# Decoder block: causal self-attention, low-rank cross-attention, expert MLP, three layer norms

A Trainium2 kernel in raw Bass, and a series of changes to it. Each change is traced through the code, then its result is given.

Five engine programs run side by side and are ordered by semaphores alone: SP issues loads and stores, Pool splits weights into high and low parts and adds the rotary products, Act copies and exponentiates, DVE does softmax and residual arithmetic, and PE multiplies, often in three passes over high and low parts. The first phase is a software pipeline over 8 head pairs of 16 units each, in which `step` runs the stages QK to ADD at offsets 8 to 0, with a static prologue, a `Fori` over 7 pairs and a static last pair. The second phase, `cross`, runs cross-attention once per batch with a `Fori` over 7 batches and a static eighth. The third, `mlp`, runs 17 chunks of gate, up and down matmuls for each of 4 token groups. Eight PSUM banks and SBUF buffers of a few slots are reused behind semaphore waits, some on a count that the last reader raises and some on a later count that follows from it.

## The inputs

The reference program's inputs, by name, type and shape:

~~~text
x: float32 [8, 256, 256]
ctx_2048: float32 [8, 64, 256]
itok_BxS_0_1023: int32 [8, 256]
L0_attn_W_Q: float32 [16, 256, 128]
L0_attn_b_Q: float32 [16, 128]
L0_attn_W_K: float32 [16, 256, 128]
L0_attn_b_K: float32 [16, 128]
L0_attn_W_V: float32 [16, 256, 128]
L0_attn_b_V: float32 [16, 128]
L0_attn_W_O: float32 [16, 128, 256]
L0_attn_b_O: float32 [256]
L0_xattn_W_kvc: float32 [256, 64]
L0_xattn_W_dq: float32 [256, 96]
L0_xattn_W_uq: float32 [96, 2048]
L0_xattn_W_qr: float32 [96, 1024]
L0_xattn_W_uk: float32 [64, 2048]
L0_xattn_W_kr: float32 [64, 64]
L0_xattn_W_uv: float32 [64, 2048]
L0_xattn_W_o: float32 [2048, 256]
L0_ffn_router_w: float32 [8, 256]
L0_ffn_w_gate: float32 [8, 256, 176]
L0_ffn_w_up: float32 [8, 256, 176]
L0_ffn_w_down: float32 [8, 176, 256]
L0_ffn_sw_gate: float32 [256, 704]
L0_ffn_sw_up: float32 [256, 704]
L0_ffn_sw_down: float32 [704, 256]
L0_ffn_shared_gate_w: float32 [256]
~~~

## The kernel

This version passes the check below. Parts that the changes do not touch are left out, as marked.

~~~python
from contextlib import ExitStack
import numpy as np
import concourse.bass as bass
from concourse import mybir
ALU = mybir.AluOpType
ACT = mybir.ActivationFunctionType
F32 = mybir.dt.float32
F32R = mybir.dt.float32r
BF16 = mybir.dt.bfloat16
I32 = mybir.dt.int32
AX_X = mybir.AxisListType.X
P = 128
B, T, D = 8, 256, 256
KC = D // P
TT = T // P
NT = B * TT
H, HD = 16, 128
PAIRS = H // 2
UNITS = 2 * B
KT, KVC, QC, R = 64, 64, 96, 64
LOOKBACK = 8
E, I, SI = 8, 176, 704
GATES = E + 1
CH = -(-(E * I + SI) // P)
LAST = E * I + SI - (CH - 1) * P
GT = 512
GROUPS = B * T // GT
GTT = GT // P
RING = 6
BIG = 1e30
XSCALE = float(1.0 / np.sqrt(HD + R).astype(np.float32))
EPS = 1e-5
NEG = -1e30
def build(nc, t, out):
    ctx = ExitStack()
    with ctx:
        def sb(name, shape, dt=F32, where=ctx):
            return where.enter_context(nc.sbuf_tensor(name, shape, dt))
        def sem(name):
            return ctx.enter_context(nc.semaphore(name))
        bank = [ctx.enter_context(nc.psum_tensor(f"bank{i}", [P, 512], F32)) for i in range(8)]
# ... lines 42 to 72 left out
        KP = sb("KP", [QC, B, H, KT], where=p2)
        krT = sb("krT", [P, B, KT], where=p2)
        pen = sb("pen", [P, NT, KT], where=p2)
        RB = sb("RB", [P, 2 * KT], where=p2)
# ... lines 77 to 92 left out
        AT = sb("AT", [KVC, H, QC], where=p2pre)
# ... lines 94 to 100 left out
        VO = sb("VO", [P, PAIRS, D], where=p2loop)
# ... lines 102 to 125 left out
        V = sb("V", [P, B, TT, 2 * HD], where=p1)
# ... lines 127 to 170 left out
        A_BANKS, KP_BANKS = (0, 1, 3, 4), (2, 0, 1, 3)
# ... lines 172 to 174 left out
        bias_in = sem("bias_in")
        qkraw_in = [sem(f"qkraw_in{i}") for i in range(2)]
        vraw_in = sem("vraw_in")
        oraw_in = sem("oraw_in")
        out_done = sem("out_done")
        consts = sem("consts")
        eps_set = sem("eps_set")
        passed_act, passed_pool, passed_pe, passed_dve = (sem("passed_" + e) for e in ("act", "pool", "pe", "dve"))
        xh_ready = sem("xh_ready")
        xl_ready = sem("xl_ready")
        y_init = sem("y_init")
        w_hi = sem("w_hi")
        wqk_ready = sem("wqk_ready")
        wv_ready = sem("wv_ready")
        wo_ready = sem("wo_ready")
# ... lines 190 to 276 left out
        e_done = sem("e_done")
        pt_cp = sem("pt_cp")
        f_done = sem("f_done")
        y2_done = sem("y2_done")
        QK, ROT, SC, NORM, TR, PV, ZLO, WO, ADD = 8, 7, 6, 5, 4, 3, 2, 1, 0
        def attention(eng, step):
            for s in range(-QK, 0):
                step(0, 0, s, 0, UNITS)
            with eng.Fori(0, PAIRS - 1) as pair:
                base = pair * UNITS
                for s in range(UNITS):
                    step(base, pair, s, 0, 2 * UNITS)
            for s in range(UNITS):
                step((PAIRS - 1) * UNITS, PAIRS - 1, s, 0, UNITS)
        def where(k):
            return k // UNITS, k % UNITS // B, k % B
        LN_GROUP = 512 // D
        def phase_one_over(eng):
            eng.wait_ge(wo_done, PAIRS * B + 8)
            eng.wait_ge(yadd_done, PAIRS * B + 1)
            eng.wait_ge(rope_done, PAIRS * UNITS)
            eng.wait_ge(zh_done, PAIRS * UNITS)
        def ln_act_std(act, n):
            act.wait_ge(mv_done, NT * (n + 1))
            act.activation(ln_std[:, :], ln_mv[:, :, 1], ACT.Sqrt, bias=eps_t[:, 0:1]).then_inc(std_done, 1)
        def ln_act_hi(act, n):
            for g in range(B):
                act.wait_ge(xt_done, B * n + g + 1)
                act.activation(xh[:, :, g * T:(g + 1) * T], ln_bank[g % 2][:, :], ACT.Copy).then_inc(xth_done, 1)
        def ln_dve_normalise(dve, n):
            dve.wait_ge(std_done, n + 1)
            dve.reciprocal(ln_rstd[:, :], ln_std[:, :]).then_inc(rstd_done, 1)
            dve.wait_ge(rstd_done, n + 1)
            for i in range(NT):
                dve.tensor_scalar(y[:, i, :], y[:, i, :], ln_mv[:, i, 0:1], ln_rstd[:, i:i + 1], ALU.subtract,
                                  ALU.mult).then_inc(xn_done, 1)
        def ln_dve_lo(dve, n):
            for g in range(B):
                dve.wait_ge(xth_done, B * n + g + 1)
                cols = slice(g * T, (g + 1) * T)
                dve.tensor_tensor(xl[:, :, cols], ln_bank[g % 2][:, :], xh[:, :, cols].bitcast(F32),
                                  ALU.subtract).then_inc(xtl_done, 1)
# ... lines 319 to 328 left out
        XW = [(wukT[:, :, :], "wukT"), (wuqT[:, :, :], "wuqT"), (wuvT[:, :, :], "wuvT"), (wox[:, :, :], "wox"),
              (ctxT[:, :, :], "ctxT"), (wkvc[:, :, :], "wkvc"), (wkr[:, :, :], "wkr"), (wdq[:, :, :], "wdq"),
              (seg_i[:, :], "seg"), (keys[:, :], "keys"), (xcosK[:, :], "xcosK"), (xsinK[:, :], "xsinK")]
        def cross(eng, prologue, body):
            prologue()
            with eng.Fori(0, B - 1) as b:
                body(b, True)
            body(B - 1, False)
        R_STEPS = 24
        def phase_two_over(eng):
            eng.wait_ge(f_done, NT)
            eng.wait_ge(y2_done, NT + 2)
            eng.wait_ge(pt_cp, 2 * NT + 2)
        UP = 2
        def mlp(eng, step, end):
            for s in range(-UP, 0):
                step(0, 0, s, 0, CH)
            for s in range(CH):
                step(0, 0, s, 0, 2 * CH)
            end(0)
            with eng.Fori(1, GROUPS - 1) as g:
                for s in range(CH):
                    step(g * CH, g, s, 0, 2 * CH)
                end(g)
            for s in range(CH):
                step((GROUPS - 1) * CH, GROUPS - 1, s, 0, CH)
            end(GROUPS - 1)
        def rows(c):
            return P if c % CH < CH - 1 else LAST
        def reuse(eng, sem_, base, k):
            if isinstance(base, int) and base + k < 2 and k < CH:
                return
            eng.wait_ge(sem_, base + (k if k % CH == 0 else k - 1))
        block = ctx.enter_context(nc.Block())
        @block.sync
        def _(sp):
            for j in range(4):
                cols = slice(j * 2 * T, (j + 1) * 2 * T)
                sp.dma_start(xraw[:, :, cols], t["xT"][:, :, cols]).then_inc(x_in[j], 16)
                if j == 0:
                    sp.dma_start(qkraw[0][:, :, :], t["wqk"][0]).then_inc(qkraw_in[0], 16)
                    sp.dma_start(cosT[:, :, :], t["cos"]).then_inc(cst_in, 16)
                    sp.dma_start(sinT[:, :, :], t["sin"]).then_inc(cst_in, 16)
                    sp.dma_start(vraw[:, :, :], t["wv"][0]).then_inc(vraw_in, 16)
                    sp.dma_start(qkraw[1][:, :, :], t["wqk"][1]).then_inc(qkraw_in[1], 16)
            sp.dma_start(oraw[:, :, :], t["wo"][0]).then_inc(oraw_in, 16)
            sp.dma_start(y[:, :, :], t["x"]).then_inc(y_in, 16)
            for dst, name in XW:
                sp.dma_start(dst, t[name]).then_inc(xw_in, 16)
            with sp.Fori(0, PAIRS - 1) as pair:
                sp.wait_ge(wqk_ready, pair * 2 + 1)
                sp.dma_start(qkraw[0][:, :, :], t["wqk"][pair * 2 + 2]).then_inc(qkraw_in[0], 16)
                sp.wait_ge(wv_ready, pair + 1)
                sp.dma_start(vraw[:, :, :], t["wv"][pair + 1]).then_inc(vraw_in, 16)
                sp.wait_ge(wqk_ready, pair * 2 + 2)
                sp.dma_start(qkraw[1][:, :, :], t["wqk"][pair * 2 + 3]).then_inc(qkraw_in[1], 16)
                sp.wait_ge(wo_ready, pair + 1)
                sp.dma_start(oraw[:, :, :], t["wo"][pair + 1]).then_inc(oraw_in, 16)
            phase_one_over(sp)
            sp.dma_start(wqr[:, :, :, :], t["wqr"]).then_inc(wqr_in, 16)
            sp.dma_start(xcosQ[:, :], t["xcosQ"]).then_inc(table_in, 16)
            sp.dma_start(xsinQ[:, :], t["xsinQ"]).then_inc(table_in, 16)
            sp.wait_ge(qr_ready, 1)
            sp.wait_ge(a_done, 1)
            for c in range(CH):
                if c >= RING:
                    sp.wait_ge(wg_ready, c - RING + 1)
                sp.dma_start(guraw[:, c % RING, :, :, :], t["wgu"][c]).then_inc(raw_in[c % RING], 16)
                sp.dma_start(dnraw[0:rows(c), c % RING, :], t["wdn"][c, 0:rows(c), :]).then_inc(raw_in[c % RING], 16)
                if c == RING - 1:
                    phase_two_over(sp)
                    sp.dma_start(rwraw[:, :, :], t["rw"]).then_inc(misc_in, 16)
                    sp.dma_start(self_[:, :], t["sel"]).then_inc(misc_in, 16)
                    sp.dma_start(enum[:, :], t["enum"]).then_inc(misc_in, 16)
            for g in range(GROUPS):
                sp.wait_ge(xn_done, 2 * NT + (g + 1) * GTT)
                sp.dma_start(out[:, g * GTT:(g + 1) * GTT, :], y[:, g * GTT:(g + 1) * GTT, :]).then_inc(out_done, 16)
            sp.wait_ge(out_done, 16 * GROUPS)
        @block.gpsimd
        def _(pool):
            splits = [0]
            def split(hi, lo, raw, raw_sem, raw_count, number, ready):
                pool.wait_ge(raw_sem, raw_count)
                pool.sem_inc(passed_pool, 1)
                pool.tensor_copy(hi, raw).then_inc(w_hi, 1)
                pool.wait_ge(w_hi, number + 1)
                pool.tensor_tensor(lo, raw, hi.bitcast(F32), ALU.subtract).then_inc(ready, 1)
            def split_qk(hh, pair, number):
                split(wqkh[hh][:, :, :], wqkl[hh][:, :, :], qkraw[hh][:, :, :], qkraw_in[hh],
                      (pair + 1) * 16, number, wqk_ready)
            def split_v(pair, number):
                split(wvh[:, :, :], wvl[:, :, :], vraw[:, :, :], vraw_in, (pair + 1) * 16, number, wv_ready)
            pool.memset(eps_t[:, :], EPS).then_inc(eps_set, 1)
            split_qk(0, 0, 0)
            split_v(0, 1)
            def step(base, pair, s, lo, hi):
                k = s + ROT
                if lo <= k < hi:
                    pool.wait_ge(ropemul_done, base + (k + 1))
                    if not (isinstance(base, int) and base + k < 2):
                        pool.wait_ge(s_done, base + (k - 1))
                    pool.tensor_tensor(qkr[:, k % 2, :, :], rcos[:, k % 2, :, :], rsin[:, k % 2, :, :],
                                       ALU.add).then_inc(rope_done, 1)
                if s == -4:
                    split_qk(1, 0, 2)
                if s == 0:
                    pool.wait_ge(wo_done, pair * B + 8)
                    split(woh[:, :, :], wol[:, :, :], oraw[:, :, :], oraw_in, (pair + 1) * 16, pair * 4 + 3,
                          wo_ready)
                if s == 1 and hi > UNITS:
                    pool.wait_ge(qk_done, base + B)
                    split_qk(0, pair + 1, pair * 4 + 4)
                if s == 3 and hi > UNITS:
                    pool.wait_ge(vmm_done, pair * B + B)
                    split_v(pair + 1, pair * 4 + 5)
                if s == 9 and hi > UNITS:
                    pool.wait_ge(qk_done, base + 2 * B)
                    split_qk(1, pair + 1, pair * 4 + 6)
# ... lines 447 to 475 left out
            def rotary(count):
                for i in range(PAIRS):
                    pool.wait_ge(rq_done, count * PAIRS + (i + 1))
                    pool.tensor_tensor(qrT[:, i, :], rq[:, i % 2, 0, :], rq[:, i % 2, 1, :], ALU.add)\
                        .then_inc(qr_ready, 1)
            def prologue():
                rotary(0)
            def body(b, more):
                if more:
                    pool.wait_ge(c_done, 2 * b + 2)
                    rotary(b + 1)
# ... lines 487 to 505 left out
        def _(act):
# ... lines 507 to 517 left out
            act.wait_ge(cst_in, 80)
            act.activation(identb[:, :], ident[:, :], ACT.Copy).then_inc(consts, 1)
            act.activation(maskb[:, :], maskf[:, :], ACT.Copy).then_inc(consts, 1)
            def step(base, pair, s, lo, hi):
                early = isinstance(base, int) and base == 0
                k = s + QK
                if lo <= k < hi:
                    ahead, hh, b = where(k)
                    act.wait_ge(qk_done, base + (k + 1))
                    if not (early and k < 2):
                        act.wait_ge(ropemul_done, base + (k - 1))
                    act.sem_inc(passed_act, 1)
                    for j in range(2):
                        col = (pair + ahead) * 4 + (2 * hh + j)
                        ins = act.activation(qkb[:, k % 2, j, :], bQK[k % 2][:, j * T:(j + 1) * T], ACT.Identity,
                                             bias=bqk[:, bass.ds(col, 1)])
                    ins.then_inc(qkb_done, 1)
                    if hh == 0:
                        act.wait_ge(vmm_done, (pair + ahead) * B + (b + 1))
                        act.wait_ge(pv_done, base + (ahead * UNITS + b + 1))
                        act.activation(V[:, b, :, :], bVO[:, :], ACT.Copy).then_inc(vcopy_done, 1)
                k = s + SC
                if lo <= k < hi:
                    act.wait_ge(max_done, base + (k + 1))
                    if not (early and k < 4):
                        act.wait_ge(t_done, base + (k - 3))
                    act.activation(prob[:, k % 4, 0:P], bS[k % 2][:, 0:P], ACT.Exp, bias=negmax[:, k % 2, 0:1],
                                   accum_out=psums[:, k % 4, 0:1])
                    act.activation(prob[:, k % 4, P:3 * P], bS[k % 2][:, P:3 * P], ACT.Exp,
                                   bias=negmax[:, k % 2, 1:2], accum_out=psums[:, k % 4, 1:2]).then_inc(exp_done, 1)
                k = s + TR
                if lo <= k < hi:
                    act.wait_ge(t_done, base + (k + 1))
                    act.wait_ge(pv_done, base + (k + 7))
                    act.activation(probT[:, k % 2, :], bT[:, 0:3 * P], ACT.Copy).then_inc(ptc_done, 1)
                k = s + PV
                if lo <= k < hi:
                    ahead, hh, b = where(k)
                    act.wait_ge(pv_done, base + (k + 9))
                    act.wait_ge(wo_done, (pair + ahead) * B + (b + 1))
                    act.sem_inc(passed_act, 1)
                    act.activation(zh[:, hh, b, :], bZ[k % 2][:, 0:T], ACT.Identity,
                                   bias=bv[:, bass.ds((pair + ahead) * 2 + hh, 1)]).then_inc(zh_done, 1)
            attention(act, step)
            phase_one_over(act)
            act.wait_ge(pre_mm, 1)
            act.activation(kvc[:, :], bank[2][:, :], ACT.Copy).then_inc(pre_cp, 1)
# ... lines 565 to 576 left out
            ln_act_hi(act, 0)
            def latent(count):
                act.wait_ge(a_done, count + 1)
                act.activation(qc[:, :], bank[4][0:QC, 0:T], ACT.Copy)
                act.activation(qch[:, :], bank[4][0:QC, 0:T], ACT.Copy).then_inc(qch_done, 1)
            def keys_of(b, count):
                act.sem_inc(passed_act, 1)
                for r in (slice(0, 64), slice(64, P)):
                    act.activation(RB[r, r], krT[r, bass.ds(b, 1), :], ACT.Copy)
                    ins = act.activation(BDh[r, r], kvc[r, bass.ds(b * KT, KT)], ACT.Copy)
                ins.then_inc(bdh_done, 1)
            def exp(b, j):
                act.wait_ge(xsub_done, 2 * b + (j + 1))
                act.activation(xs[:, j, :, :], xs[:, j, :, :], ACT.Exp).then_inc(xexp_done, 1)
            def prologue():
                act.wait_ge(pre_cp, 1)
                act.wait_ge(zero_done, 1)
                act.wait_ge(kr_done, 1)
                keys_of(0, 0)
                latent(0)
            def body(b, more):
                for e in range(4):
                    if e == 2:
                        exp(b, 0)
                    act.wait_ge(vo_mm, 4 * b + (e + 1))
                    act.wait_ge(y2_done, 2 * b + 2)
                    act.activation(VO[:, 2 * e:2 * e + 2, :], bank[4 + e % 2][:, :], ACT.Copy).then_inc(vo_cp, 1)
                if more:
                    act.wait_ge(bd_ready, b + 1)
                    keys_of(b + 1, b + 1)
                    latent(b + 1)
                exp(b, 1)
                for j in range(TT):
                    for half in range(2):
                        act.wait_ge(e_done, 4 * b + (2 * j + half + 1))
                        act.activation(xpT[:, j, 4 * half:4 * half + 4, :], bank[6 + half][:, :], ACT.Copy)\
                            .then_inc(pt_cp, 1)
            cross(act, prologue, body)
            ln_act_std(act, 1)
            ln_act_hi(act, 1)
            phase_two_over(act)
            act.wait_ge(misc_in, 48)
            act.activation(sel[:, :], self_[:, :], ACT.Copy).then_inc(sel_done, 1)
            for g in range(GROUPS):
                act.wait_ge(lgT_mm, g + 1)
# ... lines 622 to 631 left out
            def step(base, g, s, lo, hi):
                k = s + UP
                if lo <= k < hi:
                    b, r = k % CH % 2, rows(k)
                    act.wait_ge(g_done, base + (k + 1))
                    reuse(act, gut_done, base, k)
                    act.activation(act_g[0:r, b, :], bank[b][0:r, :], ACT.Silu).then_inc(silu_done, 1)
                    act.wait_ge(hf_done, base + (k + 1))
                    reuse(act, d_done, base, k)
                    act.activation(hh_[0:r, b, :], hf[0:r, b, :], ACT.Copy).then_inc(hh_done, 1)
                if s == 4 and not (isinstance(g, int) and g == 0):
                    std(g - 1)
            def std(g):
                act.wait_ge(mv_done, 2 * NT + g * GTT + GTT)
                act.sem_inc(passed_act, 1)
                cols = bass.ds(g * GTT, GTT)
                act.activation(ln_std[:, cols], ln_mv[:, cols, 1], ACT.Sqrt, bias=eps_t[:, 0:1]).then_inc(std_done, 1)
            def end(g):
                if isinstance(g, int) and g == GROUPS - 1:
                    std(g)
            mlp(act, step, end)
        @block.vector
        def _(dve):
            for b in range(B):
                dve.wait_ge(xh_ready, b + 1)
                cols = slice(b * T, (b + 1) * T)
                dve.tensor_tensor(xl[:, :, cols], xraw[:, :, cols], xh[:, :, cols].bitcast(F32),
                                  ALU.subtract).then_inc(xl_ready, 1)
            dve.wait_ge(cst_in, 80)
            dve.sem_inc(yadd_done, 1)
            def step(base, pair, s, lo, hi):
                early = isinstance(base, int) and base == 0
                k = s + NORM
                if lo <= k < hi:
                    dve.wait_ge(exp_done, base + (k + 1))
                    dve.reciprocal(prec[:, k % 4, :], psums[:, k % 4, :]).then_inc(rec_done, 1)
                    dve.wait_ge(rec_done, base + (k + 1))
                    dve.tensor_scalar(prob[:, k % 4, 0:P], prob[:, k % 4, 0:P], prec[:, k % 4, 0:1], None, ALU.mult)
                    dve.tensor_scalar(prob[:, k % 4, P:3 * P], prob[:, k % 4, P:3 * P], prec[:, k % 4, 1:2],
                                      None, ALU.mult).then_inc(norm_done, 1)
                k = s + ROT
                if lo <= k < hi:
                    dve.wait_ge(qkb_done, base + (k + 1))
                    if not (early and k < 2):
                        dve.wait_ge(rope_done, base + (k - 1))
                    dve.tensor_tensor(rcos[:, k % 2, :, :], qkb[:, k % 2, :, :], cosT[:, :, :], ALU.mult)
                    dve.tensor_tensor(rsin[0:64, k % 2, :, :], qkb[64:P, k % 2, :, :], sinT[64:P, :, :], ALU.mult)
                    dve.tensor_tensor(rsin[64:P, k % 2, :, :], qkb[0:64, k % 2, :, :], sinT[0:64, :, :],
                                      ALU.mult).then_inc(ropemul_done, 1)
                k = s + ADD
                if lo <= k < hi and where(k)[1] == 1:
                    b = where(k)[2]
                    dve.wait_ge(wo_done, pair * B + (b + 9))
                    if early and b == 0:
                        dve.wait_ge(y_init, NT)
                    dve.wait_ge(yadd_done, pair * B + (b + 1))
                    dve.tensor_tensor(y[:, 2 * b:2 * b + 2, :], bVO[:, :], y[:, 2 * b:2 * b + 2, :],
                                      ALU.add).then_inc(yadd_done, 1)
                k = s + ZLO
                if lo <= k < hi:
                    ahead, hh, b = where(k)
                    dve.wait_ge(zh_done, base + (k + 1))
                    dve.scalar_tensor_tensor(zl[:, hh, b, :], bZ[k % 2][:, 0:T],
                                             bv[:, bass.ds((pair + ahead) * 2 + hh, 1)],
                                             zh[:, hh, b, :].bitcast(F32), ALU.add, ALU.subtract).then_inc(zl_done, 1)
                k = s + SC
                if lo <= k < hi:
                    dve.wait_ge(s_done, base + (k + 1))
                    if not (early and k < 2):
                        dve.wait_ge(exp_done, base + (k - 1))
                    dve.tensor_reduce(negmax[:, k % 2, 0:1], bS[k % 2][:, 0:P], AX_X, ALU.max, negate=True)
                    dve.tensor_reduce(negmax[:, k % 2, 1:2], bS[k % 2][:, P:3 * P], AX_X, ALU.max,
                                      negate=True).then_inc(max_done, 1)
                if s == -1:
                    dve.wait_ge(y_in, 16)
                    for i in range(NT):
                        dve.tensor_tensor(y[:, i, :], y[:, i, :], bo[:, :], ALU.add).then_inc(y_init, 1)
                    dve.wait_ge(y_init, NT)
            attention(dve, step)
            dve.wait_ge(yadd_done, PAIRS * B + 1)
            for i in range(NT):
                dve.bn_stats(ln_stats[:, i, :], y[:, i, :]).then_inc(stat_done, 1)
            for i in range(NT):
                dve.wait_ge(stat_done, i + 1)
                dve.bn_aggr(ln_mv[:, i, :], ln_stats[:, i, :]).then_inc(mv_done, 1)
            ln_dve_normalise(dve, 0)
# ... lines 718 to 726 left out
            ln_dve_lo(dve, 0)
            dve.sem_inc(y2_done, 2)
            def latent(count):
                dve.wait_ge(qch_done, count + 1)
                dve.tensor_tensor(qcl[:, :], bank[4][0:QC, 0:T], qch[:, :].bitcast(F32), ALU.subtract).then_inc(qcl_done, 1)
            def rotary(count):
                for i in range(PAIRS):
                    dve.wait_ge(qr_mm, count * PAIRS + (i + 1))
                    if not (isinstance(count, int) and count * PAIRS + i < 2):
                        dve.wait_ge(qr_ready, count * PAIRS + (i - 1))
                    src = bank[4 + (i + 1) % 2]
                    dve.tensor_tensor(rq[:, i % 2, 0, :], src[:, 0:T], xcosQ[:, :], ALU.mult)
                    dve.tensor_tensor(rq[:, i % 2, 1, :], src[:, T:2 * T], xsinQ[:, :], ALU.mult).then_inc(rq_done, 1)
            def keys_of(b, count):
                dve.wait_ge(bdh_done, count + 1)
                for r in (slice(0, 64), slice(64, P)):
                    ins = dve.tensor_tensor(BDl[r, r], kvc[r, bass.ds(b * KT, KT)], BDh[r, r].bitcast(F32), ALU.subtract)
                ins.then_inc(bd_ready, 1)
            def softmax_in(b, j):
                n = 2 * b + (j + 1)
                dve.wait_ge(c_done, n)
                dve.wait_ge(pt_cp, 4 * b + 2)
                for half in range(2):
                    dve.scalar_tensor_tensor(xs[:, j, 8 * half:8 * half + 8, :],
                                             bank[2 * j + half][:, :].rearrange("p (h k) -> p h k", h=8), XSCALE,
                                             pen[:, bass.ds(2 * b + j, 1), :].broadcast_to([P, 8, KT]),
                                             ALU.mult, ALU.add).then_inc(xs_done, 1)
                dve.wait_ge(xs_done, 4 * b + (2 * j + 2))
                dve.tensor_reduce(xmax[:, j, :], xs[:, j, :, :], AX_X, ALU.max).then_inc(xmax_done, 1)
                dve.wait_ge(xmax_done, n)
                dve.tensor_tensor(xs[:, j, :, :], xs[:, j, :, :], xmax[:, j, :].unsqueeze(2).broadcast_to([P, H, KT]),
                                  ALU.subtract).then_inc(xsub_done, 1)
# ... lines 759 to 767 left out
            def add_stats(b, j):
                n = 2 * b + (j + 1)
                dve.wait_ge(f_done, n)
                rows = y[:, bass.ds(2 * b + j, 1), :]
                dve.tensor_tensor(rows, bank[2 * j][:, 0:D], rows, ALU.add).then_inc(y2_done, 1)
                dve.wait_ge(y2_done, n + 2)
                dve.sem_inc(passed_dve, 1)
                dve.bn_stats(ln_stats[:, j, :], rows).then_inc(stat_done, 1)
                dve.wait_ge(stat_done, NT + n)
                dve.sem_inc(passed_dve, 1)
                dve.bn_aggr(mv_tile[:, j, :], ln_stats[:, j, :]).then_inc(aggr_done, 1)
                dve.wait_ge(aggr_done, n)
                dve.tensor_copy(ln_mv[:, bass.ds(2 * b + j, 1), :], mv_tile[:, j:j + 1, :]).then_inc(mv_done, 1)
            def prologue():
                dve.wait_ge(table_in, 32)
                dve.wait_ge(zero_done, 1)
                keys_of(0, 0)
                latent(0)
                rotary(0)
                dve.wait_ge(pen_step, 5)
# ... lines 788 to 802 left out
            def then(ins):
                count[0] += 1
                ins.then_inc(r_step, 1)
                dve.wait_ge(r_step, count[0])
# ... lines 807 to 838 left out
            def step(base, g, s, lo, hi):
                k = s + UP
                if lo <= k < hi:
                    b, r = k % CH % 2, rows(k)
                    dve.wait_ge(silu_done, base + (k + 1))
                    dve.wait_ge(u_done, base + (k + 1))
                    dve.tensor_tensor(gu_t[0:r, b, :], bank[2 + b][0:r, :], act_g[0:r, b, :], ALU.mult).then_inc(gut_done, 1)
                    dve.wait_ge(gut_done, base + (k + 1))
                    dve.wait_ge(k_done, base + (k + 1))
                    reuse(dve, hh_done, base, k)
                    dve.tensor_tensor(hf[0:r, b, :], bank[4 + b][0:r, :], gu_t[0:r, b, :], ALU.mult).then_inc(hf_done, 1)
                    dve.wait_ge(hh_done, base + (k + 1))
                    dve.tensor_tensor(hl_[0:r, b, :], hf[0:r, b, :], hh_[0:r, b, :].bitcast(F32),
                                      ALU.subtract).then_inc(hl_done, 1)
                if s == 5 and not (isinstance(g, int) and g == 0):
                    normalise(g - 1)
            def normalise(g):
# ... lines 856 to 862 left out
            def end(g):
                dve.wait_ge(d_done, g * CH + CH)
                for j in range(2):
                    part = y[:, bass.ds(g * GTT + 2 * j, 2), :]
                    dve.tensor_tensor(part, bank[6 + j][:, :], part, ALU.add).then_inc(y3_done, 1)
                dve.wait_ge(y3_done, g * 2 + 2)
                dve.sem_inc(passed_dve, 1)
                for i in range(GTT):
                    dve.bn_stats(ln_stats[:, i, :], y[:, bass.ds(g * GTT + i, 1), :]).then_inc(stat_done, 1)
                dve.wait_ge(stat_done, 2 * NT + g * GTT + GTT)
                dve.sem_inc(passed_dve, 1)
                for i in range(GTT):
                    ins = dve.bn_aggr(mv_tile[:, i, :], ln_stats[:, i, :])
                ins.then_inc(aggr_done, 1)
                dve.wait_ge(aggr_done, NT + g + 1)
                dve.tensor_copy(ln_mv[:, bass.ds(g * GTT, GTT), :], mv_tile[:, :, :]).then_inc(mv_done, GTT)
                if isinstance(g, int) and g == GROUPS - 1:
                    normalise(g)
            mlp(dve, step, end)
        @block.tensor
        def _(pe):
            pe.wait_ge(consts, 2)
            pe.sem_inc(pv_done, 8)
            pe.sem_inc(wo_done, 8)
            def three_pass(dst, lh, ll, rh, rl, first, last):
                pe.matmul(dst, lh, rh, start=first, stop=False)
                pe.matmul(dst, ll, rh, start=False, stop=False)
                return pe.matmul(dst, lh, rl, start=False, stop=last)
            def step(base, pair, s, lo, hi):
                early = isinstance(base, int) and base == 0
                k = s + SC
                if lo <= k < hi:
                    pe.wait_ge(rope_done, base + (k + 1))
                    if not (early and k < 2):
                        pe.wait_ge(exp_done, base + (k - 1))
                    dst, r = bS[k % 2], qkr[:, k % 2, :, :]
                    pe.matmul(dst[:, 0:P], r[:, 0, 0:P], r[:, 1, 0:P], start=True, stop=False)
                    pe.matmul(dst[:, 0:P], identb[:, :], maskb[:, :], start=False, stop=True)
                    pe.matmul(dst[:, P:3 * P], r[:, 0, P:T], r[:, 1, :], start=True, stop=False)
                    pe.matmul(dst[:, 2 * P:3 * P], identb[:, :], maskb[:, :], start=False, stop=True).then_inc(s_done, 1)
                k = s + QK
                if lo <= k < hi:
# ... lines 905 to 907 left out
                    if b == 0:
                        pe.wait_ge(wqk_ready, pair * 2 + (2 * ahead + hh + 1))
                    if not (early and k < 2):
                        pe.wait_ge(qkb_done, base + (k - 1))
                    cols = slice(b * T, (b + 1) * T)
                    for j in range(2):
                        dst = bQK[k % 2][:, j * T:(j + 1) * T]
                        for c in range(KC):
                            w = slice(j * HD, (j + 1) * HD)
                            ins = three_pass(dst, wqkh[hh][:, c, w], wqkl[hh][:, c, w], xh[:, c, cols], xl[:, c, cols],
                                             c == 0, c == KC - 1)
                    ins.then_inc(qk_done, 1)
                    if hh == 0:
                        if b == 0:
                            pe.wait_ge(wv_ready, pair + (ahead + 1))
                        if not (early and ahead == 0 and b == 0):
                            pe.wait_ge(vcopy_done, (pair + ahead) * B + b)
                        if s > B - 1:
                            pe.wait_ge(yadd_done, pair * B + (s - B + 2))
                        for i in range(TT):
                            rows = slice(b * T + i * P, b * T + (i + 1) * P)
                            for c in range(KC):
                                ins = three_pass(bVO[:, i * 2 * HD:(i + 1) * 2 * HD], xh[:, c, rows], xl[:, c, rows],
                                                 wvh[:, c, :], wvl[:, c, :], c == 0, c == KC - 1)
                        ins.then_inc(vmm_done, 1)
                k = s + TR
                if lo <= k < hi:
                    pe.wait_ge(norm_done, base + (k + 1))
                    if not (early and k < 1):
                        pe.wait_ge(ptc_done, base + k)
                    for i, q in enumerate((0, 1, 2)):
# ... lines 939 to 941 left out
                if lo <= k < hi:
                    ahead, hh, b = where(k)
                    pe.wait_ge(ptc_done, base + (k + 1))
                    if hh == 0:
                        pe.wait_ge(vcopy_done, (pair + ahead) * B + (b + 1))
                    if not (early and k < 2):
                        pe.wait_ge(zl_done, base + (k - 1))
                    dst, w = bZ[k % 2][:, 0:T], slice(hh * HD, (hh + 1) * HD)
                    pe.matmul(dst, V[:, b, 0, w], probT[:, k % 2, 0:2 * P], start=True, stop=False)
                    pe.matmul(dst[:, P:T], V[:, b, 1, w], probT[:, k % 2, 2 * P:3 * P], start=False,
                              stop=True).then_inc(pv_done, 1)
                k = s + WO
                if lo <= k < hi and where(k)[1] == 1:
                    b = where(k)[2]
                    pe.wait_ge(zl_done, base + (k + 1))
                    if b == 0:
                        pe.wait_ge(wo_ready, pair + 1)
                    pe.wait_ge(yadd_done, pair * B + (b + 1))
                    pe.wait_ge(vcopy_done, pair * B + (B + (s - B + 1 if s >= B and hi > UNITS else 0)))
                    for i in range(TT):
                        rows = slice(i * P, (i + 1) * P)
                        for hh in range(2):
                            ins = three_pass(bVO[:, i * D:(i + 1) * D], zh[:, hh, b, rows], zl[:, hh, b, rows],
                                             woh[:, hh, :], wol[:, hh, :], hh == 0, hh == 1)
                    ins.then_inc(wo_done, 1)
            attention(pe, step)
# ... lines 968 to 1001 left out
            def latent(b, count):
                for c in range(KC):
                    ins = three_pass(bank[4][0:QC, 0:T], wdqh[:, c, :], wdql[:, c, :], xh[:, c, bass.ds(b * T, T)],
                                     xl[:, c, bass.ds(b * T, T)], c == 0, c == KC - 1)
                ins.then_inc(a_done, 1)
# ... lines 1007 to 1016 left out
            def prologue():
                latent(0, 0)
                rotary(0, 0)
            def body(b, more):
                pe.wait_ge(qr_ready, (b + 1) * PAIRS)
                pe.wait_ge(bd_ready, b + 1)
                for j in range(TT):
                    pe.wait_ge(y2_done, 2 * b + (j + 1))
                    rows = slice(j * P, (j + 1) * P)
                    for half in range(2):
# ... lines 1027 to 1046 left out
                for j in range(TT):
                    pe.wait_ge(xp_ready, 2 * b + (j + 1))
                    for half in range(2):
                        pe.wait_ge(pt_cp, 4 * b + (2 * j + half + 1))
                        for i in range(4):
                            src = xs[:, j, 8 * half + 2 * i:8 * half + 2 * i + 2, :].rearrange("p h k -> p (h k)")
                            ins = pe.transpose(bank[6 + half][:, i * P:(i + 1) * P], src, ident[:, :])
                        ins.then_inc(e_done, 1)
                    pe.wait_ge(pt_cp, 4 * b + (2 * j + 4))
                    pe.wait_ge(vo_cp, 4 * b + 4)
                    for i in range(PAIRS):
                        ins = pe.matmul(bank[2 * j][:, 0:D], xpT[:, j, i, :], VO[:, i, :], start=i == 0,
                                        stop=i == PAIRS - 1)
                    ins.then_inc(f_done, 1)
            cross(pe, prologue, body)
            pe.wait_ge(y2_done, NT + 2)
            ln_pe_transpose(pe, 1)
            pe.wait_ge(xtl_done, 2 * B)
# ... lines 1065 to 1076 left out
            def combined():
                pe.wait_ge(r_step, R_STEPS)
                for i in range(NT):
                    j, n = i // 8, i % 8
                    ins = pe.transpose(bank[5 + j].bitcast(BF16)[0:3 * GATES, n * P:(n + 1) * P],
                                       cpart[:, i, :, :].rearrange("p a e -> p (a e)"), identb[:, :])
                    if n == 7:
                        ins.then_inc(comb_mm, 1)
                pe.wait_ge(comb_cp, 2)
                pe.wait_ge(sel_done, 1)
            def step(base, g, s, lo, hi):
                k = s + UP
                if lo <= k < hi:
                    c, b, r = k % CH, k % CH % 2, rows(k)
                    cols = bass.ds((g + k // CH) * GT, GT)
                    pe.wait_ge(wg_ready, c + 1)
                    for j, used in ((0, silu_done), (1, gut_done)):
                        reuse(pe, used, base, k)
                        for kc in range(KC):
                            ins = three_pass(bank[2 * j + b][0:P, :], guh[:, c, j, kc, 0:P], gul[:, c, j, kc, 0:P],
                                             xh[:, kc, cols], xl[:, kc, cols], kc == 0, kc == KC - 1)
                        ins.then_inc((g_done, u_done)[j], 1)
                    if isinstance(base, int) and base + k == 0:
                        combined()
                    reuse(pe, hf_done, base, k)
                    pe.sem_inc(passed_pe, 1)
                    pe.matmul(bank[4 + b][:, :], sel[:, c * P:(c + 1) * P], combT[:, cols], start=True, stop=True)\
                        .then_inc(k_done, 1)
                k = s
                if lo <= k < hi:
                    b, r = k % 2, rows(k)
                    pe.wait_ge(hl_done, base + (k + 1))
                    if k == 0 and not (isinstance(g, int) and g == 0):
                        pe.wait_ge(y3_done, g * 2)
                    for i in range(GTT):
                        rs = slice(i * P, (i + 1) * P)
                        dst = bank[6 + i // 2][:, i % 2 * D:(i % 2 + 1) * D]
                        for n, (l, w) in enumerate(((hh_, dnh), (hl_, dnh), (hh_, dnl))):
                            ins = pe.matmul(dst, l[0:r, b, rs], w[0:r, k, :], start=k == 0 and n == 0 and i % 2 == 0,
                                            stop=k == CH - 1 and n == 2, skip_group_check=True)
                    ins.then_inc(d_done, 1)
# ... lines 1118 to 1126 left out
def layout(inp):
# ... lines 1128 to 1153 left out
    a["sel"] = np.tile((expert[None, :] == np.arange(GATES)[:, None]).astype(np.float32), (3, 1))
# ... lines 1155 to 1170 left out
    for name, count in (("K", KT), ("Q", T)):
# ... lines 1172 to 1174 left out
        a["xcos" + name] = np.tile(np.cos(ang), (4, 1)).astype(np.float32)
        a["xsin" + name] = np.tile(np.concatenate([-np.sin(ang), np.sin(ang)]), (2, 1)).astype(np.float32)
    a["ident"] = np.eye(P, dtype=np.float32)
    q = np.arange(P)
    a["mask"] = np.where(q[None, :] > q[:, None], np.float32(NEG), np.float32(0))
    return {k: np.ascontiguousarray(v) for k, v in a.items()}
def program(nc, arrays):
    t = {k: nc.dram_tensor("in_" + k, v.shape, mybir.dt.from_np(v.dtype), kind="ExternalInput").ap()
         for k, v in arrays.items()}
    out = nc.dram_tensor("out", (B * T, D), F32, kind="ExternalOutput").ap()
    build(nc, t, out.rearrange("(n p) d -> p n d", p=P))
def kernel(**inputs):
    import concourse.bacc as bacc
    from concourse.bass_utils import run_bass_kernel_spmd
    arrays = layout(inputs)
    nc = bacc.Bacc("TRN2", target_bir_lowering=False, num_devices=1)
    program(nc, arrays)
    r = run_bass_kernel_spmd(nc, [{"in_" + k: v for k, v in arrays.items()}], core_ids=[0])
    return r.results[0]["out"].reshape(B, T, D)
~~~

## The check

Each version is built for the chip and then run in the instruction-level simulator with its race detector on. The run must end, and the outputs must be finite and agree with the reference within bounds. A version can fail by a data race (a PSUM bank conflict among them), a semaphore race, a deadlock, NaN or inf, wrong values, a read of memory that it has not written, or a refusal by the build. The simulator fills memory that was never written with NaN and refuses most reads of bytes that still belong to an earlier tile.

## Change 1, to the kernel above

~~~diff
--- before.py
+++ after.py
@@ -293,7 +293,7 @@
         LN_GROUP = 512 // D
         def phase_one_over(eng):
             eng.wait_ge(wo_done, PAIRS * B + 8)
-            eng.wait_ge(yadd_done, PAIRS * B + 1)
+            eng.wait_ge(yadd_done, PAIRS * B)
             eng.wait_ge(rope_done, PAIRS * UNITS)
             eng.wait_ge(zh_done, PAIRS * UNITS)
         def ln_act_std(act, n):
@@ -658,7 +658,6 @@
                 dve.tensor_tensor(xl[:, :, cols], xraw[:, :, cols], xh[:, :, cols].bitcast(F32),
                                   ALU.subtract).then_inc(xl_ready, 1)
             dve.wait_ge(cst_in, 80)
-            dve.sem_inc(yadd_done, 1)
             def step(base, pair, s, lo, hi):
                 early = isinstance(base, int) and base == 0
                 k = s + NORM
@@ -684,7 +683,8 @@
                     dve.wait_ge(wo_done, pair * B + (b + 9))
                     if early and b == 0:
                         dve.wait_ge(y_init, NT)
-                    dve.wait_ge(yadd_done, pair * B + (b + 1))
+                    if not early or b:
+                        dve.wait_ge(yadd_done, pair * B + b)
                     dve.tensor_tensor(y[:, 2 * b:2 * b + 2, :], bVO[:, :], y[:, 2 * b:2 * b + 2, :],
                                       ALU.add).then_inc(yadd_done, 1)
                 k = s + ZLO
@@ -708,7 +708,7 @@
                         dve.tensor_tensor(y[:, i, :], y[:, i, :], bo[:, :], ALU.add).then_inc(y_init, 1)
                     dve.wait_ge(y_init, NT)
             attention(dve, step)
-            dve.wait_ge(yadd_done, PAIRS * B + 1)
+            dve.wait_ge(yadd_done, PAIRS * B)
             for i in range(NT):
                 dve.bn_stats(ln_stats[:, i, :], y[:, i, :]).then_inc(stat_done, 1)
             for i in range(NT):
@@ -745,7 +745,8 @@
             def softmax_in(b, j):
                 n = 2 * b + (j + 1)
                 dve.wait_ge(c_done, n)
-                dve.wait_ge(pt_cp, 4 * b + 2)
+                if not isinstance(b, int) or b:
+                    dve.wait_ge(e_done, 4 * b)
                 for half in range(2):
                     dve.scalar_tensor_tensor(xs[:, j, 8 * half:8 * half + 8, :],
                                              bank[2 * j + half][:, :].rearrange("p (h k) -> p h k", h=8), XSCALE,
@@ -923,7 +924,7 @@
                         if not (early and ahead == 0 and b == 0):
                             pe.wait_ge(vcopy_done, (pair + ahead) * B + b)
                         if s > B - 1:
-                            pe.wait_ge(yadd_done, pair * B + (s - B + 2))
+                            pe.wait_ge(yadd_done, pair * B + (s - B + 1))
                         for i in range(TT):
                             rows = slice(b * T + i * P, b * T + (i + 1) * P)
                             for c in range(KC):
@@ -956,7 +957,8 @@
                     pe.wait_ge(zl_done, base + (k + 1))
                     if b == 0:
                         pe.wait_ge(wo_ready, pair + 1)
-                    pe.wait_ge(yadd_done, pair * B + (b + 1))
+                    if not (early and b == 0):
+                        pe.wait_ge(yadd_done, pair * B + b)
                     pe.wait_ge(vcopy_done, pair * B + (B + (s - B + 1 if s >= B and hi > UNITS else 0)))
                     for i in range(TT):
                         rows = slice(i * P, (i + 1) * P)
~~~

The change drops the initial increment of yadd_done, lowers the waits on it by one, and makes softmax_in wait on e_done instead of pt_cp. Two things are to be checked: whether every yadd_done wait inside Fori is valid and names the intended add at each bound, zero included, and whether softmax_in's e_done wait is valid and protects xs for every b, the first included.

In `attention`, pairs 0 to 6 run under `Fori` with a register `base`, and pair 7 has `base` 112, so `early` is false wherever ADD (k = s) or WO (k = s + 1) has work. DVE's add of batch b is number pair * 8 + b + 1. DVE's add and PE's WO both wait for `pair * B + b`, the adds before it. The V matmul at s = 8..15 follows the WO of batch s - 8 and waits for `pair * B + (s - B + 1)`, that batch's add. Pair 0, batch 0 asks for 0, which any count meets. The total is 64, and `phase_one_over` asks for 64. Each bound names the add it should.

PE's transposes read `xs` and raise `e_done` once per j and half, four per trip, so `4 * b` counts every transpose of the earlier trips: 0 on trip 0, 28 for b = 7. Each copy that raises `pt_cp` first waits for its `e_done`, so the transposes finish before the copies the old wait counted. `xs` is rewritten only after its transposes have read it.

Verdict: it passes the check.

Result: the version passed the check.

## Change 2, on top of change 1

~~~diff
--- before.py
+++ after.py
@@ -179,7 +179,6 @@
         out_done = sem("out_done")
         consts = sem("consts")
         eps_set = sem("eps_set")
-        passed_act, passed_pool, passed_pe, passed_dve = (sem("passed_" + e) for e in ("act", "pool", "pe", "dve"))
         xh_ready = sem("xh_ready")
         xl_ready = sem("xl_ready")
         y_init = sem("y_init")
@@ -409,7 +408,7 @@
             splits = [0]
             def split(hi, lo, raw, raw_sem, raw_count, number, ready):
                 pool.wait_ge(raw_sem, raw_count)
-                pool.sem_inc(passed_pool, 1)
+                pool.wait_ge(eps_set, 1)
                 pool.tensor_copy(hi, raw).then_inc(w_hi, 1)
                 pool.wait_ge(w_hi, number + 1)
                 pool.tensor_tensor(lo, raw, hi.bitcast(F32), ALU.subtract).then_inc(ready, 1)
@@ -526,7 +525,7 @@
                     act.wait_ge(qk_done, base + (k + 1))
                     if not (early and k < 2):
                         act.wait_ge(ropemul_done, base + (k - 1))
-                    act.sem_inc(passed_act, 1)
+                    act.wait_ge(eps_set, 1)
                     for j in range(2):
                         col = (pair + ahead) * 4 + (2 * hh + j)
                         ins = act.activation(qkb[:, k % 2, j, :], bQK[k % 2][:, j * T:(j + 1) * T], ACT.Identity,
@@ -555,7 +554,7 @@
                     ahead, hh, b = where(k)
                     act.wait_ge(pv_done, base + (k + 9))
                     act.wait_ge(wo_done, (pair + ahead) * B + (b + 1))
-                    act.sem_inc(passed_act, 1)
+                    act.wait_ge(eps_set, 1)
                     act.activation(zh[:, hh, b, :], bZ[k % 2][:, 0:T], ACT.Identity,
                                    bias=bv[:, bass.ds((pair + ahead) * 2 + hh, 1)]).then_inc(zh_done, 1)
             attention(act, step)
@@ -580,7 +579,7 @@
                 act.activation(qc[:, :], bank[4][0:QC, 0:T], ACT.Copy)
                 act.activation(qch[:, :], bank[4][0:QC, 0:T], ACT.Copy).then_inc(qch_done, 1)
             def keys_of(b, count):
-                act.sem_inc(passed_act, 1)
+                act.wait_ge(eps_set, 1)
                 for r in (slice(0, 64), slice(64, P)):
                     act.activation(RB[r, r], krT[r, bass.ds(b, 1), :], ACT.Copy)
                     ins = act.activation(BDh[r, r], kvc[r, bass.ds(b * KT, KT)], ACT.Copy)
@@ -599,7 +598,8 @@
                     if e == 2:
                         exp(b, 0)
                     act.wait_ge(vo_mm, 4 * b + (e + 1))
-                    act.wait_ge(y2_done, 2 * b + 2)
+                    if not isinstance(b, int) or b:
+                        act.wait_ge(f_done, 2 * b)
                     act.activation(VO[:, 2 * e:2 * e + 2, :], bank[4 + e % 2][:, :], ACT.Copy).then_inc(vo_cp, 1)
                 if more:
                     act.wait_ge(bd_ready, b + 1)
@@ -643,7 +643,7 @@
                     std(g - 1)
             def std(g):
                 act.wait_ge(mv_done, 2 * NT + g * GTT + GTT)
-                act.sem_inc(passed_act, 1)
+                act.wait_ge(eps_set, 1)
                 cols = bass.ds(g * GTT, GTT)
                 act.activation(ln_std[:, cols], ln_mv[:, cols, 1], ACT.Sqrt, bias=eps_t[:, 0:1]).then_inc(std_done, 1)
             def end(g):
@@ -772,10 +772,8 @@
                 rows = y[:, bass.ds(2 * b + j, 1), :]
                 dve.tensor_tensor(rows, bank[2 * j][:, 0:D], rows, ALU.add).then_inc(y2_done, 1)
                 dve.wait_ge(y2_done, n + 2)
-                dve.sem_inc(passed_dve, 1)
                 dve.bn_stats(ln_stats[:, j, :], rows).then_inc(stat_done, 1)
                 dve.wait_ge(stat_done, NT + n)
-                dve.sem_inc(passed_dve, 1)
                 dve.bn_aggr(mv_tile[:, j, :], ln_stats[:, j, :]).then_inc(aggr_done, 1)
                 dve.wait_ge(aggr_done, n)
                 dve.tensor_copy(ln_mv[:, bass.ds(2 * b + j, 1), :], mv_tile[:, j:j + 1, :]).then_inc(mv_done, 1)
@@ -867,11 +865,9 @@
                     part = y[:, bass.ds(g * GTT + 2 * j, 2), :]
                     dve.tensor_tensor(part, bank[6 + j][:, :], part, ALU.add).then_inc(y3_done, 1)
                 dve.wait_ge(y3_done, g * 2 + 2)
-                dve.sem_inc(passed_dve, 1)
                 for i in range(GTT):
                     dve.bn_stats(ln_stats[:, i, :], y[:, bass.ds(g * GTT + i, 1), :]).then_inc(stat_done, 1)
                 dve.wait_ge(stat_done, 2 * NT + g * GTT + GTT)
-                dve.sem_inc(passed_dve, 1)
                 for i in range(GTT):
                     ins = dve.bn_aggr(mv_tile[:, i, :], ln_stats[:, i, :])
                 ins.then_inc(aggr_done, 1)
@@ -1101,7 +1097,7 @@
                     if isinstance(base, int) and base + k == 0:
                         combined()
                     reuse(pe, hf_done, base, k)
-                    pe.sem_inc(passed_pe, 1)
+                    pe.wait_ge(sel_done, 1)
                     pe.matmul(bank[4 + b][:, :], sel[:, c * P:(c + 1) * P], combT[:, cols], start=True, stop=True)\
                         .then_inc(k_done, 1)
                 k = s
~~~

The change removes the passed_* semaphores, puts waits on eps_set or sel_done at some of their places, and makes the VO copy wait on f_done instead of y2_done. Two things are to be checked: whether each instruction that followed a passed_* increment still starts only after its operands are ready, and whether the f_done wait at 2 * b is valid and protects VO for every b.

`pool.memset(eps_t[:, :], EPS).then_inc(eps_set, 1)` stands ahead of the first `split` on Pool and waits for nothing, so `eps_set` reaches 1 and every wait for it passes. The removed increments waited for nothing themselves. The waits beside them remain: `raw_sem` before `tensor_copy`, `qk_done` before `qkb`, `pv_done` and `wo_done` before `zh`, `mv_done` in `std`, and on DVE `y2_done`, `y3_done` and `stat_done` before `bn_stats` and `bn_aggr`. `sel_done` at 1 was already awaited in `combined()` ahead of the first sel matmul, so the sel matmul's extra wait cannot block. Operands are still ready first.

PE reads `VO[:, i, :]` in eight matmuls per j, the last raising `f_done`, so two increments come per trip. On trip b, `2 * b` covers all groups of earlier trips: 0 on the first, met by any count, and 14 for b = 7. `add_stats` waits for `f_done` before it raises `y2_done`, so the new wait is met before the old one and adds no circle. `vo_mm` still orders the copy's source bank.

Verdict: it passes the check.

Result: the version passed the check.

## Change 3, on top of change 2

~~~diff
--- before.py
+++ after.py
@@ -178,7 +178,6 @@
         oraw_in = sem("oraw_in")
         out_done = sem("out_done")
         consts = sem("consts")
-        eps_set = sem("eps_set")
         xh_ready = sem("xh_ready")
         xl_ready = sem("xl_ready")
         y_init = sem("y_init")
@@ -408,7 +407,7 @@
             splits = [0]
             def split(hi, lo, raw, raw_sem, raw_count, number, ready):
                 pool.wait_ge(raw_sem, raw_count)
-                pool.wait_ge(eps_set, 1)
+                pool.wait_ge(consts, 1)
                 pool.tensor_copy(hi, raw).then_inc(w_hi, 1)
                 pool.wait_ge(w_hi, number + 1)
                 pool.tensor_tensor(lo, raw, hi.bitcast(F32), ALU.subtract).then_inc(ready, 1)
@@ -417,7 +416,7 @@
                       (pair + 1) * 16, number, wqk_ready)
             def split_v(pair, number):
                 split(wvh[:, :, :], wvl[:, :, :], vraw[:, :, :], vraw_in, (pair + 1) * 16, number, wv_ready)
-            pool.memset(eps_t[:, :], EPS).then_inc(eps_set, 1)
+            pool.memset(eps_t[:, :], EPS).then_inc(consts, 1)
             split_qk(0, 0, 0)
             split_v(0, 1)
             def step(base, pair, s, lo, hi):
@@ -525,7 +524,7 @@
                     act.wait_ge(qk_done, base + (k + 1))
                     if not (early and k < 2):
                         act.wait_ge(ropemul_done, base + (k - 1))
-                    act.wait_ge(eps_set, 1)
+                    act.wait_ge(consts, 1)
                     for j in range(2):
                         col = (pair + ahead) * 4 + (2 * hh + j)
                         ins = act.activation(qkb[:, k % 2, j, :], bQK[k % 2][:, j * T:(j + 1) * T], ACT.Identity,
@@ -554,7 +553,7 @@
                     ahead, hh, b = where(k)
                     act.wait_ge(pv_done, base + (k + 9))
                     act.wait_ge(wo_done, (pair + ahead) * B + (b + 1))
-                    act.wait_ge(eps_set, 1)
+                    act.wait_ge(consts, 1)
                     act.activation(zh[:, hh, b, :], bZ[k % 2][:, 0:T], ACT.Identity,
                                    bias=bv[:, bass.ds((pair + ahead) * 2 + hh, 1)]).then_inc(zh_done, 1)
             attention(act, step)
@@ -579,7 +578,7 @@
                 act.activation(qc[:, :], bank[4][0:QC, 0:T], ACT.Copy)
                 act.activation(qch[:, :], bank[4][0:QC, 0:T], ACT.Copy).then_inc(qch_done, 1)
             def keys_of(b, count):
-                act.wait_ge(eps_set, 1)
+                act.wait_ge(consts, 1)
                 for r in (slice(0, 64), slice(64, P)):
                     act.activation(RB[r, r], krT[r, bass.ds(b, 1), :], ACT.Copy)
                     ins = act.activation(BDh[r, r], kvc[r, bass.ds(b * KT, KT)], ACT.Copy)
@@ -643,7 +642,7 @@
                     std(g - 1)
             def std(g):
                 act.wait_ge(mv_done, 2 * NT + g * GTT + GTT)
-                act.wait_ge(eps_set, 1)
+                act.wait_ge(consts, 1)
                 cols = bass.ds(g * GTT, GTT)
                 act.activation(ln_std[:, cols], ln_mv[:, cols, 1], ACT.Sqrt, bias=eps_t[:, 0:1]).then_inc(std_done, 1)
             def end(g):
@@ -878,7 +877,7 @@
             mlp(dve, step, end)
         @block.tensor
         def _(pe):
-            pe.wait_ge(consts, 2)
+            pe.wait_ge(consts, 3)
             pe.sem_inc(pv_done, 8)
             pe.sem_inc(wo_done, 8)
             def three_pass(dst, lh, ll, rh, rl, first, last):
~~~

The change removes eps_set, lets the eps_t memset increment consts, moves the eps_set waits to consts at 1, and raises the tensor engine's wait to 3. Two things are to be checked: whether consts at 3 is reached and implies that identb, maskb and eps_t are all written, and whether every read of eps_t is ordered after the memset although consts at 1 has several possible sources.

`consts` gets three increments of 1: from Pool's memset of `eps_t` and from Act's copies into `identb` and `maskb`. `pe.wait_ge(consts, 3)` therefore needs all three, is reached, and implies that all three are written.

The printed reads of `eps_t` are Act's Sqrt activations, which take it as bias. In `std`, the wait at 1 could be met by Act's own `identb` copy. Yet `mv_done` there counts DVE work fed by PE's matmuls, which stand behind PE's wait for 3, so the memset is done.

What breaks is Pool's own wait. In `split_qk(0, 0, 0)`, Pool waits for `qkraw_in[0]` at 16 and then runs `pool.wait_ge(consts, 1)`. The memset can meet it. So can the `identb` copy, since the printed line ahead of that copy is `act.wait_ge(cst_in, 80)`, a count of DMA completions that says nothing of Pool. Two unordered engines can each satisfy one wait, which is a semaphore race. A chip would not be harmed: the `tensor_copy` that follows reads only `raw`, guarded by `raw_sem`.

Verdict: it fails with a semaphore race.

Result: the version failed with a semaphore race.

~~~text
SemaphoreRace: Activation (I-632) increments semaphore 112:consts from 1 to 2 and is not ordered after Pool (I-186)'s wait for it >= 1, which can be met by Pool (I-183) (incremented it to 1) and also by this update: on hardware the wait may pass after either.
~~~

## Change 4, to the kernel above

~~~diff
--- before.py
+++ after.py
@@ -599,7 +599,8 @@
                     if e == 2:
                         exp(b, 0)
                     act.wait_ge(vo_mm, 4 * b + (e + 1))
-                    act.wait_ge(y2_done, 2 * b + 2)
+                    if not isinstance(b, int) or b:
+                        act.wait_ge(f_done, 2 * b)
                     act.activation(VO[:, 2 * e:2 * e + 2, :], bank[4 + e % 2][:, :], ACT.Copy).then_inc(vo_cp, 1)
                 if more:
                     act.wait_ge(bd_ready, b + 1)
@@ -745,7 +746,8 @@
             def softmax_in(b, j):
                 n = 2 * b + (j + 1)
                 dve.wait_ge(c_done, n)
-                dve.wait_ge(pt_cp, 4 * b + 2)
+                if not isinstance(b, int) or b:
+                    dve.wait_ge(e_done, 4 * b)
                 for half in range(2):
                     dve.scalar_tensor_tensor(xs[:, j, 8 * half:8 * half + 8, :],
                                              bank[2 * j + half][:, :].rearrange("p (h k) -> p h k", h=8), XSCALE,
~~~

The change makes the VO copy wait on f_done at 2 * b instead of y2_done, and softmax_in wait on e_done at 4 * b instead of pt_cp. Two things are to be checked: whether the f_done wait is valid and protects VO on every trip of Fori, the first included, and whether the e_done wait is valid and protects xs on every such trip.

PE reads `VO[:, i, :]` in eight matmuls per j, and the last carries `ins.then_inc(f_done, 1)`. The Trainium skill's page "TensorE: Matmul & The Clock Gate" states that matmuls complete in program order, so one increment covers its eight. Two come per trip, and `2 * b` counts every group of trips 0 to b - 1. Under `Fori` b is a register, so the guard always emits the wait: trip 0 asks for 0, which any count meets, trip 6 for 12, and the static `body(B - 1, False)` for 14. `add_stats` awaits `f_done` before raising `y2_done`, so the new wait closes no circle. `VO` is free when Act writes it.

The transposes of `xs` raise `e_done` once per j and half, four per trip. `softmax_in` asks for 0, 4, up to 24 under `Fori` and 28 after it, so every transpose of the earlier trips has read `xs`. The copies behind `pt_cp` wait for those same increments, so the new wait is the weaker one and still covers these reads.

Verdict: it passes the check.

Result: the version passed the check.

## Change 5, on top of change 4

~~~diff
--- before.py
+++ after.py
@@ -644,7 +644,7 @@
                     std(g - 1)
             def std(g):
                 act.wait_ge(mv_done, 2 * NT + g * GTT + GTT)
-                act.sem_inc(passed_act, 1)
+                act.wait_ge(eps_set, 1)
                 cols = bass.ds(g * GTT, GTT)
                 act.activation(ln_std[:, cols], ln_mv[:, cols, 1], ACT.Sqrt, bias=eps_t[:, 0:1]).then_inc(std_done, 1)
             def end(g):
@@ -746,8 +746,7 @@
             def softmax_in(b, j):
                 n = 2 * b + (j + 1)
                 dve.wait_ge(c_done, n)
-                if not isinstance(b, int) or b:
-                    dve.wait_ge(e_done, 4 * b)
+                dve.wait_ge(pt_cp, 4 * b + 2)
                 for half in range(2):
                     dve.scalar_tensor_tensor(xs[:, j, 8 * half:8 * half + 8, :],
                                              bank[2 * j + half][:, :].rearrange("p (h k) -> p h k", h=8), XSCALE,
~~~

The change replaces the passed_act increment in std with a wait on eps_set, and returns softmax_in to its wait on pt_cp at 4 * b + 2. Two things are to be checked: whether std's Sqrt activation runs only after ln_mv and eps_t are written, and whether the remaining f_done wait at 2 * b before the VO copy is valid and sufficient for every b, the first included.

`mv_done` rises by 16 in the first layer norm, by one for each of the 16 `add_stats` calls, and by `GTT` = 4 per group with the `tensor_copy` into `ln_mv[:, bass.ds(g * GTT, GTT), :]`. The bound in `std` is `2 * NT + g * GTT + GTT`, that is 32 + 4g + 4, reached exactly by group g's copy. `eps_set` is raised by `pool.memset(eps_t[:, :], EPS).then_inc(eps_set, 1)`, which Pool issues before its first `split` and without a wait. The wait at 1 therefore passes and names the write of `eps_t`. The removed increment ordered nothing, so the Sqrt has both operands.

The matmuls that read `VO[:, i, :]` raise `f_done` once per j, two per trip. `2 * b` counts those of all earlier trips: 0 on the first trip, which any count meets, 12 on the last under `Fori`, and 14 for the static b = 7. PE waits for `vo_cp` at `4 * b + 4` before reading the new values. `softmax_in` again waits for `pt_cp` as the kernel did, and each counted copy waits for `e_done` first, so `xs` stays covered.

Verdict: it passes the check.

Result: the version passed the check.

## Change 6, on top of change 4

~~~diff
--- before.py
+++ after.py
@@ -599,8 +599,7 @@
                     if e == 2:
                         exp(b, 0)
                     act.wait_ge(vo_mm, 4 * b + (e + 1))
-                    if not isinstance(b, int) or b:
-                        act.wait_ge(f_done, 2 * b)
+                    act.wait_ge(y2_done, 2 * b + 2)
                     act.activation(VO[:, 2 * e:2 * e + 2, :], bank[4 + e % 2][:, :], ACT.Copy).then_inc(vo_cp, 1)
                 if more:
                     act.wait_ge(bd_ready, b + 1)
~~~

The change returns the VO copy to its wait on y2_done at 2 * b + 2 and leaves softmax_in waiting on e_done at 4 * b. Two things are to be checked: whether the y2_done wait keeps the copy from overwriting VO while matmuls still read it, and whether softmax_in's e_done wait is valid and protects xs for every b of Fori, the first included.

DVE runs `dve.sem_inc(y2_done, 2)` before the cross-attention loop and adds one in each `add_stats(b, j)`, two per trip. The bound `2 * b + 2` thus means that all 2b adds of earlier trips are done; on trip 0 the initial 2 meets it. Each `add_stats` first waits for `f_done` at `n = 2 * b + (j + 1)`, and PE raises `f_done` on the last of the eight matmuls that read `VO[:, i, :]`. When Act passes the wait, the matmuls of every earlier trip have finished with `VO`, and the copy overwrites nothing in use.

`e_done` rises after each set of four transposes that read `xs[:, j, ...]`, for two j and two halves, so four per trip. Under `Fori` b is a register, so the guard emits the wait on every trip. It asks for 0 on trip 0, which any count meets, 4 on trip 1 and 24 on trip 6; the static b = 7 asks for 28. Those counts cover every transpose of the earlier trips, so `scalar_tensor_tensor` writes `xs` after they have read it.

Verdict: it passes the check.

Result: the version passed the check.
